# A change to a kernel

A Trainium2 kernel in raw Bass. Each change is traced through the code before it is run; then its result is given, and at the end why.

## The inputs

From the reference program:

~~~python
kernel_name = 'mk_sandwich_d2_jaxref_r8_6951f2'
~~~

The reference program's inputs, by name, type and shape:

~~~text
L0_attn_x: float32 [16, 512, 128]
L0_attn_A: float32 [128]
L0_attn_B: float32 [128, 128]
L0_attn_W: float32 [128, 128]
L0_attn_b: float32 [128]
L0_ffn_n1_w: float32 [128]
L0_ffn_n2_w: float32 [128]
L0_ffn_wq: float32 [128, 128]
L0_ffn_wk: float32 [128, 128]
L0_ffn_wv: float32 [128, 128]
L0_ffn_wo: float32 [128, 128]
L0_ffn_qn_w: float32 [8]
L0_ffn_kn_w: float32 [8]
L0_ffn_gate_w: float32 [4, 128]
L0_ffn_e0_up: float32 [256, 128]
L0_ffn_e0_down: float32 [128, 256]
L0_ffn_e1_w1: float32 [256, 128]
L0_ffn_e1_w2: float32 [256, 128]
L0_ffn_e1_down: float32 [128, 256]
L0_ffn_e2_l1: float32 [256, 128]
L0_ffn_e2_l2: float32 [256, 256]
L0_ffn_e2_l3: float32 [256, 256]
L0_ffn_e2_l4: float32 [128, 256]
L0_ffn_e3_down: float32 [128, 128]
L0_ffn_e3_up: float32 [256, 128]
L0_ffn_e3_out: float32 [128, 256]
L1_attn_Wa_w: float32 [32, 128]
L1_attn_Wa_b: float32 [32]
L1_attn_log_gamma: float32 []
L1_attn_WB_w: float32 [32, 128]
L1_attn_WB_b: float32 [32]
L1_attn_WC_w: float32 [128, 32]
L1_attn_WC_b: float32 [128]
L1_attn_D_skip: float32 [128]
L1_attn_ln_w: float32 [128]
L1_attn_ln_b: float32 [128]
L1_ffn_w_gate: int32 [384, 128]
L1_ffn_w_up: int32 [384, 128]
L1_ffn_w_down: int32 [128, 384]
~~~

## The kernel

This version passes the check below. Parts that the changes do not touch are left out, as marked.

~~~python
import math
from contextlib import ExitStack
import numpy as np
import concourse.bass as bass
from concourse import mybir
F32 = mybir.dt.float32
BF16 = mybir.dt.bfloat16
I32 = mybir.dt.int32
ALU = mybir.AluOpType
ACT = mybir.ActivationFunctionType
AX = mybir.AxisListType
P = 128
B, T, D = 16, 512, 128
NT = T // P
TILES = B * NT
LN_EPS = 1e-5
RMS_EPS = 1.1920929e-07
HEADS, HD = 16, 8
# ... lines 19 to 22 left out
STATE = 32
FREQS = STATE // 2
SLOTS = 6
# ... lines 26 to 35 left out
def constant_table():
# ... lines 37 to 41 left out
    row = np.arange(P)
    same = (row[:, None] // 64 == row[None, :] // 64) & (row[:, None] % PAIRS == row[None, :] % PAIRS)
    put("headmean", same / HD)
    n, f = np.arange(STATE)[:, None], np.arange(FREQS)[None, :]
    turn = 2 * np.pi * ((n * f) % STATE) / STATE
    alt = (-1.0) ** np.arange(STATE)
    re, im = np.cos(turn), -np.sin(turn)
    twice = np.where(f == 0, 1.0, 2.0) / STATE
    dre, dim = np.zeros((P, 2, P)), np.zeros((P, 2, P))
    ire, iim = np.zeros((P, 2, P)), np.zeros((P, 2, P))
    dny, iny = np.zeros((P, 2, 8)), np.zeros((8, 2, P))
    for half in range(2):
        for j in range(4):
            rows, cols = slice(STATE * j, STATE * (j + 1)), slice(FREQS * (4 * half + j), FREQS * (4 * half + j + 1))
            dre[rows, half, cols], dim[rows, half, cols] = re, im
            ire[cols, half, rows], iim[cols, half, rows] = (re * twice).T, (im * twice).T
            dny[rows, half, 4 * half + j] = alt
            iny[4 * half + j, half, rows] = alt / STATE
    put("dft_re", dre.reshape(P, -1)), put("dft_im", dim.reshape(P, -1)), put("dft_ny", dny.reshape(P, -1))
    put("inv_re", ire.reshape(P, -1)), put("inv_im", iim.reshape(P, -1)), put("inv_ny", iny.reshape(8, -1))
# ... lines 62 to 80 stand in the diff
    return max(n, 0) if isinstance(n, int) else n
def in_twos(eng, first, second):
    first(0, 0)
    with eng.Fori(0, B // 2 - 1) as i:
        first(i, 1)
        second(i, 0)
        first(i + 1, 0)
        second(i, 1)
    last = B // 2 - 1
    first(last, 1)
    second(last, 0)
    second(last, 1)
def tiles(buf, b):
    return buf[:, bass.ds(b * NT, NT), :]
def per_tile(stat):
    return stat.unsqueeze(2).to_broadcast([P, NT, D])
def layer_stats(nc, dve, src, stats, moments):
    for t in range(NT):
        nc.vector.bn_stats(stats[:, t, :], src[:, t, :])
    dve.drain()
    for t in range(NT):
        nc.vector.bn_aggr(moments[:, t, :], stats[:, t, :])
    dve.drain()
def build(nc, io):
    with ExitStack() as whole:
        def sb(name, shape, dt=F32, ctx=whole):
            return ctx.enter_context(nc.sbuf_tensor(name, shape, dt))
        X = sb("X", [P, TILES, D])
        XL = sb("XL", [P, TILES, D])
        const = sb("const", [P, NCONST])
        ident = const[:, COLS["ident"][0]:COLS["ident"][1]]
        minus_half = sb("minus_half", [P, 16])
        bank = [whole.enter_context(nc.psum_tensor(f"bank{n}", [P, 512], F32)) for n in range(8)]
# ... lines 114 to 116 left out
        for phase in PHASES:
            with ExitStack() as ctx:
                phase(ctx=ctx, sb=lambda name, shape, dt=F32, ctx=ctx: sb(name, shape, dt, ctx),
                      sem=lambda name, ctx=ctx: ctx.enter_context(nc.semaphore(name)), **common)
def const_part(const, name, rows=P):
    return const[0:rows, COLS[name][0]:COLS[name][1]]
def bcast_rows(ap, n=P):
    return ap.rearrange("(a n) -> a n", a=1).to_broadcast([n, ap.shape[0]])
def column(ap):
    return ap.rearrange("(n a) -> n a", a=1)
def first_layer(nc, io, X, XL, const, ident, minus_half, bank, ctx, sb, sem, scratch):
    BT, WT = sb("s1_BT", [P, P]), sb("s1_WT", [P, P])
    Acol, Arow = sb("s1_A", [P, 1]), sb("s1_Abc", [P, T])
    bias, ones = sb("s1_bias", [1, NT * D]), sb("s1_ones", [1, P])
    stats, moments = sb("s1_stats", [P, NT, 6]), sb("s1_moments", [P, 2, 2, NT, 2])
    ve, rstd = sb("s1_ve", [P, 2, 2, NT]), sb("s1_rstd", [P, 2, 2, NT])
    xl, z = sb("s1_xl", [P, 2, NT, D]), sb("s1_z", [P, 2, NT, D])
    stats2 = sb("s1_stats2", [P, NT, 6])
    xT, h = sb("s1_xT", [P, 2, T]), sb("s1_h", [P, 2, T])
    loaded, x_in = sem("s1_loaded"), [sem(f"s1_x{n}") for n in range(4)]
    filled = sem("s1_filled")
    var1, rstd1, var2, rstd2 = sem("s1_var1"), sem("s1_rstd1"), sem("s1_var2"), sem("s1_rstd2")
    xl_ready, turned, xT_ready, u_ready = sem("s1_xl_ready"), sem("s1_turned"), sem("s1_xT_ready"), sem("s1_u_ready")
    h_ready, y_ready, z_ready, added = sem("s1_h_ready"), sem("s1_y_ready"), sem("s1_z_ready"), sem("s1_added")
    xT_bank, u_bank, y_bank = bank[0:2], bank[2:4], bank[4:6]
    x_dram = io["x"].rearrange("b (t p) f -> p (b t) f", p=P)
    PIECE, LOADS = TILES // 4, 8 * 16
    STAGES, PEELED = 5, 6
    with nc.Block() as block:
        @block.sync
        def _(sp):
            sp.dma_start(const[:, :], io["consts"][:, :]).then_inc(loaded, 16)
            for n in range(4):
                sp.dma_start(X[:, n * PIECE:(n + 1) * PIECE, :], x_dram[:, n * PIECE:(n + 1) * PIECE, :]).then_inc(x_in[n], 16)
                if n == 0:
                    sp.dma_start(BT[:, :], io["BT"][:, :]).then_inc(loaded, 16)
                    sp.dma_start(WT[:, :], io["WT"][:, :]).then_inc(loaded, 16)
                    sp.dma_start(Acol[:, :], column(io["A"])).then_inc(loaded, 16)
                    for t in range(NT):
                        sp.dma_start(bias[:, t * D:(t + 1) * D], io["b"].rearrange("(a f) -> a f", a=1)).then_inc(loaded, 16)
        @block.vector
        def _(dve):
            nc.vector.memset(ones[:, :], 1.0)
            nc.vector.memset(minus_half[:, :], -0.5).then_inc(filled, 1)
            dve.wait_ge(loaded, LOADS)
            nc.vector.tensor_copy(Arow[:, :], Acol[:, :].to_broadcast([P, T]))
            def x_stats(i, p):
                b = 2 * i + p
                if isinstance(b, int):
                    dve.wait_ge(x_in[b * NT // PIECE], 16)
                    if b == PEELED - 1:
                        for n in range(4):
                            dve.wait_ge(x_in[n], 16)
                layer_stats(nc, dve, tiles(X, b), stats, moments[:, p, 0, :, :])
                nc.vector.tensor_scalar(ve[:, p, 0, :], moments[:, p, 0, :, 1], LN_EPS, None, ALU.add).then_inc(var1, 1)
                dve.drain()
            def normalise(i, p):
                b = 2 * i + p
                dve.wait_ge(rstd1, b + 1)
                dve.wait_ge(turned, counted(b - 1))
                for t in range(NT):
                    last = nc.vector.tensor_scalar(xl[:, p, t, :], X[:, b * NT + t, :], moments[:, p, 0, t, 0:1],
                                                   rstd[:, p, 0, t:t + 1], ALU.subtract, ALU.mult)
                last.then_inc(xl_ready, 1)
                dve.drain()
            def scan(i, p):
                b = 2 * i + p
                dve.wait_ge(u_ready, b + 1)
                dve.wait_ge(y_ready, counted(b - 1))
                nc.vector.tensor_tensor_scan(h[:, p, :], Arow[:, :], u_bank[p][:, :], 0.0, ALU.mult, ALU.add).then_inc(h_ready, 1)
            def y_stats(i, p):
                b = 2 * i + p
                dve.wait_ge(y_ready, b + 1)
                layer_stats(nc, dve, y_bank[p][:, :].rearrange("p (t f) -> p t f", t=NT), stats2, moments[:, p, 1, :, :])
                nc.vector.tensor_scalar(ve[:, p, 1, :], moments[:, p, 1, :, 1], LN_EPS, None, ALU.add).then_inc(var2, 1)
                dve.drain()
            def normalise_y(i, p):
                b = 2 * i + p
                dve.wait_ge(rstd2, b + 1)
                dve.wait_ge(added, counted(b - 1))
                for t in range(NT):
                    last = nc.vector.tensor_scalar(z[:, p, t, :], y_bank[p][:, t * P:(t + 1) * P], moments[:, p, 1, t, 0:1],
                                                   rstd[:, p, 1, t:t + 1], ALU.subtract, ALU.mult)
                last.then_inc(z_ready, 1)
                dve.drain()
            pipeline(dve, STAGES, (4, normalise_y), (0, x_stats), (1, normalise), (3, y_stats), (2, scan))
        @block.gpsimd
        def _(pool):
            pool.wait_ge(filled, 1)
            def invert_x(i, p):
                pool.wait_ge(var1, 2 * i + p + 1)
                nc.gpsimd.tensor_tensor(rstd[:, p, 0, :], ve[:, p, 0, :], minus_half[:, 0:NT], ALU.pow).then_inc(rstd1, 1)
            def invert_y(i, p):
                pool.wait_ge(var2, 2 * i + p + 1)
                nc.gpsimd.tensor_tensor(rstd[:, p, 1, :], ve[:, p, 1, :], minus_half[:, 0:NT], ALU.pow).then_inc(rstd2, 1)
            def add(i, p):
                b = 2 * i + p
                pool.wait_ge(z_ready, b + 1)
                nc.gpsimd.tensor_tensor(tiles(X, b), tiles(X, b), z[:, p, :, :], ALU.add).then_inc(added, 1)
            pipeline(pool, STAGES, (4, add), (0, invert_x), (3, invert_y))
        @block.scalar
        def _(act):
            def copy_xT(i, p):
                b = 2 * i + p
                act.wait_ge(turned, b + 1)
                act.wait_ge(u_ready, counted(b - 1))
                nc.scalar.activation(xT[:, p, :], xT_bank[p][:, :], ACT.Copy).then_inc(xT_ready, 1)
            pipeline(act, STAGES, (1, copy_xT))
        @block.tensor
        def _(pe):
            pe.wait_ge(loaded, LOADS)
            pe.wait_ge(filled, 1)
            def turn(i, p):
                b = 2 * i + p
                pe.wait_ge(xl_ready, b + 1)
                pe.wait_ge(xT_ready, counted(b - 1))
                for t in range(NT):
                    last = nc.tensor.transpose(xT_bank[p][:, t * P:(t + 1) * P], xl[:, p, t, :], ident)
                last.then_inc(turned, 1)
            def project(i, p):
                b = 2 * i + p
                pe.wait_ge(xT_ready, b + 1)
                pe.wait_ge(h_ready, counted(b - 1))
                nc.tensor.matmul(u_bank[p][:, :], BT[:, :], xT[:, p, :], start=True, stop=True).then_inc(u_ready, 1)
            def output(i, p):
                b = 2 * i + p
                pe.wait_ge(h_ready, b + 1)
                pe.wait_ge(z_ready, counted(b - 1))
# ... lines 245 to 248 left out
                last.then_inc(y_ready, 1)
            pipeline(pe, STAGES, (3, output), (2, project), (1, turn))
ROWS = SLOTS * HD * 2
SHIFTED = ROWS + 6
def qkv_layer(nc, io, X, XL, const, ident, minus_half, bank, ctx, sb, sem, scratch):
    STAGES = 6
    Wq, Wk, Wv = sb("q_Wq", [P, D]), sb("q_Wk", [P, D]), sb("q_Wv", [P, D])
    cols = sb("q_cols", [P, 4])
    stats, moments = sb("q_stats", [P, NT, 6]), sb("q_moments", [P, 2, NT, 2])
    ve, rstd = sb("q_ve", [P, 2, 2, NT]), sb("q_rstd", [P, 2, 2, NT])
    h, hT = sb("q_h", [P, 2, NT, D]), sb("q_hT", [P, 2, T])
# ... lines 260 to 262 left out
    loaded, filled = sem("q_loaded"), sem("q_filled")
    var1, rstd1, h_ready, turned, hT_ready = sem("q_var"), sem("q_rstd"), sem("q_h_ready"), sem("q_turned"), sem("q_hT_ready")
# ... lines 265 to 271 left out
    with nc.Block() as block:
# ... lines 273 to 292 left out
        def _(dve):
# ... lines 294 to 296 left out
            def x_stats(i, p):
                layer_stats(nc, dve, tiles(X, 2 * i + p), stats, moments[:, p, :, :])
                nc.vector.tensor_scalar(ve[:, p, 0, :], moments[:, p, :, 1], LN_EPS, None, ALU.add)
                nc.vector.tensor_scalar(ve[:, p, 1, :], moments[:, p, :, 1], 1.0 + RMS_EPS, LN_EPS * RMS_EPS, ALU.mult,
                                        ALU.add).then_inc(var1, 1)
                dve.drain()
            def normalise(i, p):
                b = 2 * i + p
                dve.wait_ge(rstd1, b + 1)
                dve.wait_ge(turned, counted(b - 1))
                for t in range(NT):
                    nc.vector.tensor_scalar(XL[:, b * NT + t, :], X[:, b * NT + t, :], moments[:, p, t, 0:1], rstd[:, p, 0, t:t + 1],
                                            ALU.subtract, ALU.mult)
                    last = nc.vector.tensor_scalar(h[:, p, t, :], X[:, b * NT + t, :], moments[:, p, t, 0:1], rstd[:, p, 1, t:t + 1],
                                                   ALU.subtract, ALU.mult)
                last.then_inc(h_ready, 1)
                dve.drain()
# ... lines 314 to 326 left out
        def _(pool):
            def invert(i, p):
                pool.wait_ge(var1, 2 * i + p + 1)
                nc.gpsimd.tensor_tensor(rstd[:, p, :, :], ve[:, p, :, :], minus_half[:, 0:2 * NT].rearrange("p (a t) -> p a t", a=2),
                                        ALU.pow).then_inc(rstd1, 1)
# ... lines 332 to 372 left out
        def _(pe):
            pe.wait_ge(loaded, 96)
            def turn(i, p):
# ... lines 376 to 381 left out
            def project(i, p):
# ... lines 383 to 427 left out
def attention_layer(nc, io, X, XL, const, ident, minus_half, bank, ctx, sb, sem, scratch):
# ... lines 429 to 440 left out
    loaded, prepared = sem("a_loaded"), sem("a_prepared")
# ... lines 442 to 446 left out
    pv_done, outT_ready, turned, ao_ready = sem("a_pv_done"), sem("a_outT_ready"), sem("a_turned"), sem("a_ao_ready")
# ... lines 448 to 471 left out
    with nc.Block() as block:
        @block.sync
        def _(sp):
            sp.dma_start(Wo[:, :], io["WoT"][:, :]).then_inc(loaded, 16)
            sp.wait_ge(prepared, 3)
            def load(b, p):
                for hf in range(2):
# ... lines 479 to 481 left out
                    for par in range(2):
                        src = stack[bass.ds(b, 1), :, :, par * 64:par * 64 + 64, :].rearrange("a c k (d r) n -> (a c) k d r n", r=PAIRS)
                        slot = 0
                        for c in range(3):
                            rows = slice((par * SLOTS + slot) * HD, (par * SLOTS + slot + 3 - c) * HD)
# ... lines 487 to 501 left out
        def _(pe):
            pe.wait_ge(loaded, 16)
            pe.wait_ge(prepared, 5)
            def step(kind, g, k, b, p):
# ... lines 506 to 579 left out
        def _(act):
            act.wait_ge(prepared, 5)
            def step(kind, g, k, b, p):
# ... lines 583 to 600 left out
                if kind == "shift":
# ... lines 602 to 605 left out
                    for part in range(3):
                        for par in range(2):
                            row = ROWS + 3 * par + part
# ... lines 609 to 612 left out
        def _(dve):
# ... lines 614 to 627 left out
            def step(kind, g, k, b, p):
# ... lines 629 to 661 left out
        def _(pool):
            pool.wait_ge(prepared, 5)
            def step(kind, g, k, b, p):
# ... lines 665 to 688 left out
EXPERTS = 4
HC2 = 2
MOE_ORDER = [("up", "e0u", "x", 1, 2), ("up", "e1a", "x", 1, 2), ("up", "e1b", "x", 1, 2), ("up", "e2a", "x", 1, 2),
# ... lines 692 to 697 left out
def expert_layer(nc, io, X, XL, const, ident, minus_half, bank, ctx, sb, sem, scratch):
    STAGES = 6
    W = {name: sb(f"e_{name}", [P, n, HC2 * P if name != "e3a" else P]) for name, n in
# ... lines 701 to 704 left out
    stats, moments = sb("e_stats", [P, NT, 6]), sb("e_moments", [P, NT, 2])
    stats2, moments2 = sb("e_stats2", [P, NT, 6]), sb("e_moments2", [P, 2, NT, 2])
    ve, rstd = sb("e_ve", [P, 2, 2, NT]), sb("e_rstd", [P, 2, 2, NT])
# ... lines 708 to 714 left out
    loaded, filled = sem("e_loaded"), sem("e_filled")
    names = "var1 rstd1 var2 rstd2 xf_ready turned xfT_ready logits_ready logits_taken diff_ready exp_ready up_ready act_done mul_done out_ready out_taken z_ready added"
    (var1, rstd1, var2, rstd2, xf_ready, turned, xfT_ready, logits_ready, logits_taken, diff_ready, exp_ready, up_ready, act_done,
     mul_done, out_ready, out_taken, z_ready, added) = (sem("e_" + x) for x in names.split())
# ... lines 719 to 723 left out
    LOADS = 16 * (len(W) + EXPERTS + 2)
# ... lines 725 to 738 left out
    with nc.Block() as block:
# ... lines 740 to 749 left out
        def _(pe):
            pe.wait_ge(loaded, LOADS)
            def turn(i, p):
# ... lines 753 to 757 left out
                last.then_inc(turned, 1)
# ... lines 759 to 791 left out
            half = MOE_ORDER.index(("out", 1)) + 1
# ... lines 793 to 795 left out
        def _(act):
            act.wait_ge(loaded, LOADS)
            def copy_xfT(i, p):
                b = 2 * i + p
                act.wait_ge(turned, b + 1)
                nc.scalar.activation(xfT[:, p, :], xT_bank[:, :], ACT.Copy, scale=n2w[:, 0:1]).then_inc(xfT_ready, 1)
# ... lines 802 to 817 left out
        def _(pool):
            nc.gpsimd.memset(euler[:, :], math.e)
            pool.drain()
            def invert_x(i, p):
                pool.wait_ge(var1, 2 * i + p + 1)
                nc.gpsimd.tensor_tensor(rstd[:, p, 0, :], ve[:, p, 0, :], minus_half[:, 0:NT], ALU.pow).then_inc(rstd1, 1)
            def exponentials(i, p):
                pool.wait_ge(diff_ready, 2 * i + p + 1)
                nc.gpsimd.tensor_tensor(pr[:, :, :].rearrange("p t e -> p (t e)"), euler[:, :],
                                        part[:, :, :].rearrange("p t e -> p (t e)"), ALU.pow).then_inc(exp_ready, 1)
            def invert_y(i, p):
                pool.wait_ge(var2, 2 * i + p + 1)
                nc.gpsimd.tensor_tensor(rstd[:, p, 1, :], ve[:, p, 1, :], minus_half[:, 0:NT], ALU.pow).then_inc(rstd2, 1)
            def add(i, p):
                b = 2 * i + p
                pool.wait_ge(z_ready, b + 1)
                nc.gpsimd.tensor_tensor(tiles(X, b), tiles(X, b), z[:, p, :, :], ALU.add).then_inc(added, 1)
            pipeline(pool, STAGES, (5, add), (0, invert_x), (2, exponentials), (4, invert_y))
        @block.vector
        def _(dve):
            earlier = const_part(const, "earlier").rearrange("p (i j) -> p i j", i=EXPERTS)
            def f_stats(i, p):
# ... lines 840 to 842 left out
                nc.vector.scalar_tensor_tensor(ve[:, p, 0, :], moments[:, :, 1], RMS_EPS, top[:, :], ALU.add, ALU.add).then_inc(var1, 1)
                dve.drain()
            def scale(i, p):
                b = 2 * i + p
                dve.wait_ge(rstd1, b + 1)
                dve.wait_ge(turned, counted(b - 1))
# ... lines 849 to 902 left out
            def combine(i, p, n_out):
                b, e = 2 * i + p, MOE_OUTS[n_out]
                dve.wait_ge(out_ready, b * EXPERTS + n_out + 1)
                for t in range(NT):
                    acc = XL[:, b * NT + t, MASKED:D]
                    last = nc.vector.scalar_tensor_tensor(acc, out_bank[n_out % 2][:, t * WIDE:(t + 1) * WIDE],
                                                          wts[:, t, e:e + 1], acc, ALU.mult, ALU.add)
                last.then_inc(out_taken, 1)
                dve.drain()
            def y_stats(i, p):
                layer_stats(nc, dve, tiles(XL, 2 * i + p), stats2, moments2[:, p, :, :])
                nc.vector.tensor_scalar(ve[:, p, 1, :], moments2[:, p, :, 1], LN_EPS, None, ALU.add).then_inc(var2, 1)
                dve.drain()
            def normalise_y(i, p):
                b = 2 * i + p
                dve.wait_ge(rstd2, b + 1)
                dve.wait_ge(added, counted(b - 1))
                for t in range(NT):
                    last = nc.vector.tensor_scalar(z[:, p, t, :], XL[:, b * NT + t, :], moments2[:, p, t, 0:1], rstd[:, p, 1, t:t + 1],
                                                   ALU.subtract, ALU.mult)
                last.then_inc(z_ready, 1)
                dve.drain()
# ... lines 925 to 954 stand in the diff
    squares, mag = sb("s3_squares", [P, 2, SETS, T]), sb("s3_mag", [P, SETS, T])
    An, Un, Hn, gn = (sb(f"s3_{x}", [8, SETS, T]) for x in ("An", "Un", "Hn", "gn"))
    two = sb("s3_two", [P, 1])
    by, ends = sb("s3_by", [P, 3, 4, SETS * CHUNKS]), sb("s3_ends", [P, 2, 4, SETS * CHUNKS])
    loaded, gamma_ready = sem("s3_loaded"), sem("s3_gamma")
# ... lines 960 to 965 stand in the diff
            sp.dma_start(WaT[:, :], io["WaT"][:, :]).then_inc(loaded, 16)
            sp.dma_start(WBT[:, :], io["WBT"][:, :]).then_inc(loaded, 16)
            sp.dma_start(WCT[:, :], io["WCT4"][:, :]).then_inc(loaded, 16)
            for n, name in enumerate(("ln_w", "ln_b", "Wa_b4", "WB_b4")):
# ... lines 970 to 1042 stand in the diff
    ny = const_part(const, "dft_ny")
    hp_h = HP[:, :, :, :].rearrange("p (c k) m s -> p c k (m s)", c=2)
    with nc.Block() as block:
        @block.tensor
        def _(pe):
            for n, (src, mat) in enumerate(((a_in, re), (a_in, im), (u_in, re), (u_in, im))):
                for s in range(SETS):
                    for half in range(2):
                        last = nc.tensor.matmul(bank[2 * n + s][:, :], mat[:, half * P:(half + 1) * P], src[:, 2 * s + half, :],
                                                start=(half == 0), stop=(half == 1))
                    last.then_inc(spec_ready, 1)
            for n, src in enumerate((a_in, u_in)):
                for s in range(SETS):
                    pe.wait_ge(spec_taken, 2 * n + s + 1)
                    for half in range(2):
                        last = nc.tensor.matmul(bank[2 * n + s][0:8, :], ny[:, half * 8:half * 8 + 8], src[:, 2 * s + half, :],
                                                start=(half == 0), stop=(half == 1))
                    last.then_inc(spec_ready, 1)
        @block.scalar
        def _(act):
            for n in range(4):
                for s in range(SETS):
                    act.wait_ge(spec_ready, 2 * n + s + 1)
                    dst = A[:, n % 2, s, :] if n < 2 else hp_h[:, n % 2, 0, s * T:(s + 1) * T]
                    nc.scalar.activation(dst, bank[2 * n + s][:, :], ACT.Copy).then_inc(spec_taken, 1)
                if n == 1:
                    act.drain()
                    nc.scalar.activation(squares[:, :, :, :], A[:, :, :, :], ACT.Square).then_inc(squared, 1)
            for n, dst in enumerate((An, Un)):
                for s in range(SETS):
                    act.wait_ge(spec_ready, 8 + 2 * n + s + 1)
                    nc.scalar.activation(dst[:, s, :], bank[2 * n + s][0:8, :], ACT.Copy)
            act.drain()
            nc.scalar.activation(gn[:, :, :], An[:, :, :], ACT.Abs)
            act.wait_ge(mag2_ready, 1)
            nc.scalar.activation(mag[:, :, :], squares[:, 0, :, :], ACT.Sqrt).then_inc(mag_ready, 1)
            act.wait_ge(clamped, 1)
            nc.scalar.activation(mag[:, :, :], mag[:, :, :], ACT.Sigmoid, scale=-2.0, bias=two[:, :])
            nc.scalar.activation(gn[:, :, :], gn[:, :, :], ACT.Sigmoid, scale=-2.0, bias=two[0:8, :]).then_inc(gate_ready, 1)
# ... lines 1082 to 1087 stand in the diff
            dve.wait_ge(mag_ready, 1)
            nc.vector.tensor_scalar(mag[:, :, :], mag[:, :, :], 1e-8, None, ALU.max)
            nc.vector.tensor_scalar(gn[:, :, :], gn[:, :, :], 1e-8, None, ALU.max).then_inc(clamped, 1)
            dve.wait_ge(gate_ready, 1)
            dve.wait_ge(spec_taken, 8)
            for c in range(2):
                nc.vector.tensor_tensor(A[:, c, :, :], A[:, c, :, :], mag[:, :, :], ALU.mult)
            nc.vector.tensor_tensor(An[:, :, :], An[:, :, :], gn[:, :, :], ALU.mult)
            dve.drain()
            for s in range(SETS):
                nc.vector.tensor_tensor_scan(Hn[:, s, :], An[:, s, :], Un[:, s, :], 0.0, ALU.mult, ALU.add)
            Am = A[:, :, :, :].rearrange("p c s (k t) -> p c (s k) t", t=CHUNK)
            M = SETS * CHUNKS
            by_re, by_im, step = by[:, 0, :, :], by[:, 1, :, :], by[:, 2, :, :]
            def times(dst, left_re, left_im, right):
                nc.vector.tensor_tensor(dst[0], left_re, right, ALU.mult)
# ... lines 1104 to 1129 left out
                    nc.vector.tensor_copy(new[:, 2 * c + 1, :, d:], v[2][:, 2 * c + 1])
                nc.vector.tensor_copy(new[:, :, :, 0:d], cur[:, :, :, 0:d])
                dve.drain()
                now, d = 1 - now, 2 * d
            flat = squares[:, :, :, :].rearrange("p c s (k t) -> p c s k t", t=CHUNK)
            hp5 = HP[:, :, :, :].rearrange("p q (s k) t -> p q s k t", s=SETS)
            carry = ends[:, now, :, :].rearrange("p q (s k) -> p q s k", s=SETS)
            n = CHUNKS - 1
            for c in range(2):
                for half, (x, y) in enumerate(((1, 2 * c), (3, 2 - 2 * c))):
                    nc.vector.tensor_tensor(flat[:, half, :, 1:, :], hp5[:, x, :, 1:, :],
                                            carry[:, y, :, 0:n].unsqueeze(3).to_broadcast([P, SETS, n, CHUNK]), ALU.mult)
                dve.drain()
                nc.vector.tensor_tensor(flat[:, 0, :, 1:, :], flat[:, 0, :, 1:, :], flat[:, 1, :, 1:, :],
                                        ALU.subtract if c == 0 else ALU.add)
                dve.drain()
# ... lines 1146 to 1227 stand in the diff
    raw = sb("s4_raw", [P, 3, HIDDEN], I32)
    wg, wu, wd = sb("s4_wg", [P, HIDDEN]), sb("s4_wu", [P, HIDDEN]), sb("s4_wd", [P, HC, D])
    stats, moments = sb("s4_stats", [P, NT, 6]), sb("s4_moments", [P, 2, 2, NT, 2])
    stats2 = sb("s4_stats2", [P, NT, 6])
    ve, rstd = sb("s4_ve", [P, 2, 2, NT]), sb("s4_rstd", [P, 2, 2, NT])
    xl, z = sb("s4_xl", [P, 2, NT, D]), sb("s4_z", [P, 2, NT, D])
    xT, yT = sb("s4_xT", [P, 2, T]), sb("s4_yT", [P, 2, T])
    silu, hid = sb("s4_silu", [P, 2, T]), sb("s4_hid", [P, 2, HC, T])
    loaded, scaled = sem("s4_loaded"), sem("s4_scaled")
    var1, rstd1, var2, rstd2 = sem("s4_var1"), sem("s4_rstd1"), sem("s4_var2"), sem("s4_rstd2")
    xl_ready, turned, xT_ready = sem("s4_xl_ready"), sem("s4_turned"), sem("s4_xT_ready")
    gate_ready, up_ready, silu_ready = sem("s4_gate_ready"), sem("s4_up_ready"), sem("s4_silu_ready")
    hid_ready, yT_ready, yT_copied, y_ready = sem("s4_hid_ready"), sem("s4_yT_ready"), sem("s4_yT_copied"), sem("s4_y_ready")
    z_ready, added, stored = sem("s4_z_ready"), sem("s4_added"), sem("s4_stored")
    xT_bank, yT_bank, y_bank, gate_bank, up_bank = bank[0], bank[1], bank[2:4], bank[4:6], bank[6:8]
    out_dram = io["out"].rearrange("b (t p) f -> p (b t) f", p=P)
    with nc.Block() as block:
        @block.sync
        def _(sp):
            sp.dma_start(raw[:, 0, :], io["w_gateT"][:, :]).then_inc(loaded, 16)
            sp.dma_start(raw[:, 1, :], io["w_upT"][:, :]).then_inc(loaded, 16)
            sp.dma_start(raw[:, 2, :].rearrange("p (c f) -> p c f", c=HC),
                         io["w_downT"].rearrange("(c p) f -> p c f", p=P)).then_inc(loaded, 16)
            with sp.Fori(0, B) as b:
                sp.wait_ge(added, b + 1)
                sp.dma_start(out_dram[:, bass.ds(b * NT, NT), :], tiles(X, b)).then_inc(stored, 16)
            sp.wait_ge(stored, 16 * B)
        @block.vector
        def _(dve):
            dve.wait_ge(loaded, 48)
            scale = float(np.float32(1.0 / 127.0))
            nc.vector.tensor_scalar(wg[:, :], raw[:, 0, :], scale, None, ALU.mult)
            nc.vector.tensor_scalar(wu[:, :], raw[:, 1, :], scale, None, ALU.mult)
            nc.vector.tensor_scalar(wd[:, :, :], raw[:, 2, :].rearrange("p (c f) -> p c f", c=HC), scale, None,
                                    ALU.mult).then_inc(scaled, 1)
            def x_stats(i, p):
                b = 2 * i + p
                layer_stats(nc, dve, tiles(X, b), stats, moments[:, p, 0, :, :])
                nc.vector.tensor_scalar(ve[:, p, 0, :], moments[:, p, 0, :, 1], LN_EPS, None, ALU.add).then_inc(var1, 1)
                dve.drain()
            def normalise(i, p):
                b = 2 * i + p
                dve.wait_ge(rstd1, b + 1)
                dve.wait_ge(turned, counted(b - 1))
                for t in range(NT):
                    last = nc.vector.tensor_scalar(xl[:, p, t, :], X[:, b * NT + t, :], moments[:, p, 0, t, 0:1],
                                                   rstd[:, p, 0, t:t + 1], ALU.subtract, ALU.mult)
                last.then_inc(xl_ready, 1)
                dve.drain()
            def gate(i, p):
                b = 2 * i + p
                dve.wait_ge(yT_ready, counted(b - 1))
                for c in range(HC):
                    dve.wait_ge(silu_ready, HC * b + c + 1)
                    dve.wait_ge(up_ready, HC * b + c + 1)
                    nc.vector.tensor_tensor(hid[:, p, c, :], silu[:, (p + c) % 2, :], up_bank[(p + c) % 2][:, :], ALU.mult).then_inc(hid_ready, 1)
            def y_stats(i, p):
                b = 2 * i + p
                dve.wait_ge(y_ready, b + 1)
                layer_stats(nc, dve, y_bank[p][:, :].rearrange("p (t f) -> p t f", t=NT), stats2, moments[:, p, 1, :, :])
                nc.vector.tensor_scalar(ve[:, p, 1, :], moments[:, p, 1, :, 1], LN_EPS, None, ALU.add).then_inc(var2, 1)
                dve.drain()
            def normalise_y(i, p):
                b = 2 * i + p
                dve.wait_ge(rstd2, b + 1)
                dve.wait_ge(added, counted(b - 1))
                for t in range(NT):
                    last = nc.vector.tensor_scalar(z[:, p, t, :], y_bank[p][:, t * P:(t + 1) * P], moments[:, p, 1, t, 0:1],
                                                   rstd[:, p, 1, t:t + 1], ALU.subtract, ALU.mult)
                last.then_inc(z_ready, 1)
                dve.drain()
            pipeline(dve, STAGES, (5, normalise_y), (0, x_stats), (1, normalise), (4, y_stats), (2, gate))
        @block.gpsimd
        def _(pool):
            def invert_x(i, p):
                pool.wait_ge(var1, 2 * i + p + 1)
                nc.gpsimd.tensor_tensor(rstd[:, p, 0, :], ve[:, p, 0, :], minus_half[:, 0:NT], ALU.pow).then_inc(rstd1, 1)
            def invert_y(i, p):
                pool.wait_ge(var2, 2 * i + p + 1)
                nc.gpsimd.tensor_tensor(rstd[:, p, 1, :], ve[:, p, 1, :], minus_half[:, 0:NT], ALU.pow).then_inc(rstd2, 1)
            def add(i, p):
                b = 2 * i + p
                pool.wait_ge(z_ready, b + 1)
                nc.gpsimd.tensor_tensor(tiles(X, b), tiles(X, b), z[:, p, :, :], ALU.add).then_inc(added, 1)
            pipeline(pool, STAGES, (5, add), (0, invert_x), (4, invert_y))
        @block.scalar
        def _(act):
            def copy_xT(i, p):
                b = 2 * i + p
                act.wait_ge(turned, b + 1)
                act.wait_ge(up_ready, counted(HC * (b - 1)))
                nc.scalar.activation(xT[:, p, :], xT_bank[:, :], ACT.Copy).then_inc(xT_ready, 1)
            def silus(i, p):
                b = 2 * i + p
                for c in range(HC):
                    act.wait_ge(gate_ready, HC * b + c + 1)
                    act.wait_ge(hid_ready, counted(HC * b + c - 1))
                    nc.scalar.activation(silu[:, (p + c) % 2, :], gate_bank[(p + c) % 2][:, :], ACT.Silu).then_inc(silu_ready, 1)
            def copy_yT(i, p):
                b = 2 * i + p
                act.wait_ge(yT_ready, b + 1)
                act.wait_ge(y_ready, counted(b - 1))
                nc.scalar.activation(yT[:, p, :], yT_bank[:, :], ACT.Copy).then_inc(yT_copied, 1)
            pipeline(act, STAGES, (3, copy_yT), (2, silus), (1, copy_xT))
        @block.tensor
        def _(pe):
            pe.wait_ge(scaled, 1)
            def turn(i, p):
# ... lines 1336 to 1340 left out
                last.then_inc(turned, 1)
            def gate_and_up(i, p):
                b = 2 * i + p
                pe.wait_ge(xT_ready, b + 1)
                for c in range(HC):
                    pe.wait_ge(silu_ready, counted(HC * b + c - 1))
                    nc.tensor.matmul(gate_bank[(p + c) % 2][:, :], wg[:, c * P:(c + 1) * P], xT[:, p, :], start=True,
                                     stop=True).then_inc(gate_ready, 1)
                    pe.wait_ge(hid_ready, counted(HC * b + c - 1))
# ... lines 1350 to 1358 left out
            def turn_y(i, p):
                b = 2 * i + p
                pe.wait_ge(yT_copied, b + 1)
                pe.wait_ge(z_ready, counted(b - 1))
                for t in range(NT):
                    last = nc.tensor.transpose(y_bank[p][:, t * P:(t + 1) * P], yT[:, p, t * P:(t + 1) * P], ident)
                last.then_inc(y_ready, 1)
            pipeline(pe, STAGES, (4, turn_y), (3, down), (2, gate_and_up), (1, turn))
def load_only(nc, io, X, XL, const, ident, minus_half, bank, ctx, sb, sem, scratch):
    l = sem("lo_in")
    with nc.Block() as block:
        @block.sync
        def _(sp):
            sp.dma_start(const[:, :], io["consts"][:, :]).then_inc(l, 16)
            sp.dma_start(X[:, :, :], io["x"].rearrange("b (t p) f -> p (b t) f", p=P)).then_inc(l, 16)
# ... lines 1374 to 1377 left out
def store_only(nc, io, X, XL, const, ident, minus_half, bank, ctx, sb, sem, scratch):
    out_done = sem("so_out")
    with nc.Block() as block:
        @block.sync
        def _(sp):
            sp.dma_start(io["out"].rearrange("b (t p) f -> p (b t) f", p=P), X[:, :, :]).then_inc(out_done, 16)
            sp.wait_ge(out_done, 16)
PHASES = [first_layer, qkv_layer, attention_layer, expert_layer, spectral_layer, swiglu_layer]
def laid_out(v):
# ... lines 1387 to 1391 left out
    return {
# ... lines 1393 to 1401 left out
        "WaT": t(a["L1_attn_Wa_w"]), "WBT": t(a["L1_attn_WB_w"]), "WCT4": np.tile(t(a["L1_attn_WC_w"]), (4, 1)),
# ... lines 1403 to 1413 left out
    arrays, io = {}, {}
# ... lines 1415 to 1417 left out
        io[name] = nc.dram_tensor(f"in_{name}", a.shape, _mybir.dt.from_np(a.dtype), kind="ExternalInput").ap()
# ... lines 1419 to 1422 left out
~~~

## The check

Each version is built for the chip and then run in the instruction-level simulator with its race detector on. The run must end, and the outputs must be finite and agree with the reference within bounds. A version can fail by a data race, a semaphore race, a deadlock, NaN or inf, wrong values, a read of memory that it has not written, or a refusal by the build. The simulator fills memory that was never written with NaN and refuses most reads of bytes that still belong to an earlier tile.

## Change 1, to the kernel above

~~~diff
--- before.py
+++ after.py
@@ -62,19 +62,19 @@
     e = np.arange(4)
     put("earlier", np.tile((e[None, :] < e[:, None]).astype(float).reshape(1, 16), (P, 1)))
     return c.astype(np.float32)
-def pipeline(eng, depth, *stages):
-    lead = depth + 1 + (depth + 1) % 2
+def pipeline(eng, depth, *stages, unroll=2):
+    lead = -(-(depth + 1) // unroll) * unroll
     def peeled(step):
         for s, work in stages:
             if 0 <= step - s < B:
-                work((step - s) // 2, (step - s) % 2)
+                work((step - s) // unroll, (step - s) % unroll)
     for step in range(lead):
         peeled(step)
-    with eng.Fori(0, (B - lead) // 2) as i:
-        for odd in range(2):
+    with eng.Fori(0, (B - lead) // unroll) as i:
+        for n in range(unroll):
             for s, work in stages:
-                p = (odd - s) % 2
-                work(i + (lead + odd - s - p) // 2, p)
+                p = (n - s) % unroll
+                work(i + (lead + n - s - p) // unroll, p)
     for step in range(B, B + depth - 1):
         peeled(step)
 def counted(n):
@@ -925,30 +925,16 @@
             pipeline(dve, STAGES, (3, weights), (3, multiply), (3, lambda i, p: combine(i, p, 0)), (5, normalise_y), (0, f_stats),
                      (1, scale), (3, lambda i, p: combine(i, p, 1)), (2, differences), (4, y_stats),
                      (3, lambda i, p: combine(i, p, 2)), (3, lambda i, p: combine(i, p, 3)))
-def staged(eng, first, second, count, unroll):
-    def after(i, p):
-        return (i, p + 1) if p + 1 < unroll else (i + 1, 0)
-    trips = count // unroll
-    first(0, 0)
-    if trips > 1:
-        with eng.Fori(0, trips - 1) as i:
-            for p in range(unroll):
-                first(*after(i, p))
-                second(i, p)
-    for p in range(unroll):
-        if p + 1 < unroll:
-            first(trips - 1, p + 1)
-        second(trips - 1, p)
 CHUNK = 16
 CHUNKS = T // CHUNK
 SETS = 2
 def spectral_layer(nc, io, X, XL, const, ident, minus_half, bank, ctx, sb, sem, scratch):
     WaT, WBT, WCT = sb("s3_WaT", [P, STATE]), sb("s3_WBT", [P, STATE]), sb("s3_WCT", [P, D])
     cols = sb("s3_cols", [P, 6])
-    skip_w, out_b = sb("s3_skip_w", [P, D]), sb("s3_out_b", [P, D])
-    stats, moments = sb("s3_stats", [P, NT, 6]), sb("s3_moments", [P, NT, 2])
-    ve, rstd = sb("s3_ve", [P, 2, NT]), sb("s3_rstd", [P, 2, NT])
-    xn, xnT = sb("s3_xn", [P, NT, D]), sb("s3_xnT", [P, T])
+    skip_w, out_b, ones = sb("s3_skip_w", [P, D]), sb("s3_out_b", [1, NT * D]), sb("s3_ones", [1, P])
+    stats, moments = sb("s3_stats", [P, NT, 6]), sb("s3_moments", [P, 2, NT, 2])
+    ve, rstd = sb("s3_ve", [P, 2, 2, NT]), sb("s3_rstd", [P, 2, 2, NT])
+    xn, xnT = sb("s3_xn", [P, 2, NT, D]), sb("s3_xnT", [P, 2, T])
     a_in, u_in = sb("s3_a", [P, 4, T]), sb("s3_u", [P, 4, T])
     A = sb("s3_A", [P, 2, SETS, T])
     HP = sb("s3_HP", [P, 4, SETS * CHUNKS, CHUNK])
@@ -960,6 +946,7 @@
     var1, rstd1 = sem("s3_var1"), sem("s3_rstd1")
     xn_ready, turned, xnT_ready, au_ready, au_taken = (sem(f"s3_{x}") for x in ("xn_ready", "turned", "xnT_ready", "au_ready", "au_taken"))
     xnT_bank, a_bank, u_bank = bank[0], bank[1], bank[2]
+    LOADS = 16 * (9 + NT)
     with nc.Block() as block:
         @block.sync
         def _(sp):
@@ -970,73 +957,74 @@
                 sp.dma_start(cols[:, n:n + 1], column(io[name])).then_inc(loaded, 16)
             sp.dma_start(cols[:, 4:5], io["log_gamma"].rearrange("(a n) -> a n", a=1).to_broadcast([P, 1])).then_inc(loaded, 16)
             sp.dma_start(skip_w[:, :], bcast_rows(io["D_skip"])).then_inc(loaded, 16)
-            sp.dma_start(out_b[:, :], bcast_rows(io["WC_b"])).then_inc(loaded, 16)
+            for t in range(NT):
+                sp.dma_start(out_b[:, t * D:(t + 1) * D], io["WC_b"].rearrange("(a f) -> a f", a=1)).then_inc(loaded, 16)
         @block.vector
         def _(dve):
-            def moments_of(i, p):
-                b = 4 * i + p
-                layer_stats(nc, dve, tiles(X, b), stats, moments)
-                nc.vector.tensor_scalar(ve[:, 0, :], moments[:, :, 1], LN_EPS, None, ALU.add)
-                nc.vector.tensor_scalar(ve[:, 1, :], moments[:, :, 1], 1.0 + LN_EPS, LN_EPS * LN_EPS, ALU.mult,
+            dve.wait_ge(gamma_ready, 1)
+            def x_stats(i, p):
+                q = p % 2
+                layer_stats(nc, dve, tiles(X, 4 * i + p), stats, moments[:, q, :, :])
+                nc.vector.tensor_scalar(ve[:, q, 0, :], moments[:, q, :, 1], LN_EPS, None, ALU.add)
+                nc.vector.tensor_scalar(ve[:, q, 1, :], moments[:, q, :, 1], 1.0 + LN_EPS, LN_EPS * LN_EPS, ALU.mult,
                                         ALU.add).then_inc(var1, 1)
+                dve.drain()
+            def normalise(i, p):
+                b, q = 4 * i + p, p % 2
                 dve.wait_ge(rstd1, b + 1)
-                dve.wait_ge(turned, b)
-                for t in range(NT):
-                    nc.vector.tensor_scalar(XL[:, b * NT + t, :], X[:, b * NT + t, :], moments[:, t, 0:1], rstd[:, 0, t:t + 1],
+                dve.wait_ge(turned, counted(b - 1))
+                for t in range(NT):
+                    nc.vector.tensor_scalar(XL[:, b * NT + t, :], X[:, b * NT + t, :], moments[:, q, t, 0:1], rstd[:, q, 0, t:t + 1],
                                             ALU.subtract, ALU.mult)
-                    last = nc.vector.tensor_scalar(xn[:, t, :], X[:, b * NT + t, :], moments[:, t, 0:1], rstd[:, 1, t:t + 1],
+                    last = nc.vector.tensor_scalar(xn[:, q, t, :], X[:, b * NT + t, :], moments[:, q, t, 0:1], rstd[:, q, 1, t:t + 1],
                                                    ALU.subtract, ALU.mult)
                 last.then_inc(xn_ready, 1)
                 dve.drain()
             def times_gamma(i, p):
                 if p == 3:
                     dve.wait_ge(au_taken, i + 1)
-                    if isinstance(i, int):
-                        dve.wait_ge(gamma_ready, 1)
                     nc.vector.tensor_scalar(a_in[:, i, :], a_in[:, i, :], cols[:, 5:6], None, ALU.mult)
-            dve.wait_ge(gamma_ready, 1)
-            staged(dve, moments_of, times_gamma, B, 4)
+            pipeline(dve, 4, (1, normalise), (0, x_stats), (3, times_gamma), unroll=4)
         @block.gpsimd
         def _(pool):
             def invert(i, p):
-                b = 4 * i + p
-                pool.wait_ge(var1, b + 1)
-                nc.gpsimd.tensor_tensor(rstd[:, :, :], ve[:, :, :], minus_half[:, 0:2 * NT].rearrange("p (a t) -> p a t", a=2),
+                q = p % 2
+                pool.wait_ge(var1, 4 * i + p + 1)
+                nc.gpsimd.tensor_tensor(rstd[:, q, :, :], ve[:, q, :, :], minus_half[:, 0:2 * NT].rearrange("p (a t) -> p a t", a=2),
                                         ALU.pow).then_inc(rstd1, 1)
-            staged(pool, invert, lambda i, p: None, B, 4)
+            pipeline(pool, 4, (0, invert), unroll=4)
         @block.scalar
         def _(act):
-            act.wait_ge(loaded, 160)
+            act.wait_ge(loaded, LOADS)
             nc.scalar.activation(cols[:, 5:6], cols[:, 4:5], ACT.Sigmoid).then_inc(gamma_ready, 1)
             def copy_xnT(i, p):
                 b = 4 * i + p
                 act.wait_ge(turned, b + 1)
-                act.wait_ge(au_ready, b)
-                nc.scalar.activation(xnT[:, :], xnT_bank[:, :], ACT.Identity, scale=cols[:, 0:1], bias=cols[:, 1:2]).then_inc(xnT_ready, 1)
+                act.wait_ge(au_ready, counted(b - 1))
+                nc.scalar.activation(xnT[:, p % 2, :], xnT_bank[:, :], ACT.Identity, scale=cols[:, 0:1], bias=cols[:, 1:2]).then_inc(xnT_ready, 1)
             def take(i, p):
                 if p == 3:
                     act.wait_ge(au_ready, 4 * i + 4)
                     nc.scalar.activation(u_in[:, i, :], u_bank[:, :], ACT.Identity, bias=cols[:, 3:4])
                     nc.scalar.activation(a_in[:, i, :], a_bank[:, :], ACT.Tanh, bias=cols[:, 2:3]).then_inc(au_taken, 1)
-            staged(act, copy_xnT, take, B, 4)
+            pipeline(act, 4, (2, take), (1, copy_xnT), unroll=4)
         @block.tensor
         def _(pe):
-            pe.wait_ge(loaded, 160)
+            pe.wait_ge(loaded, LOADS)
             def turn(i, p):
                 b = 4 * i + p
                 pe.wait_ge(xn_ready, b + 1)
                 pe.wait_ge(xnT_ready, b)
                 for t in range(NT):
-                    last = nc.tensor.transpose(xnT_bank[:, t * P:(t + 1) * P], xn[:, t, :], ident)
+                    last = nc.tensor.transpose(xnT_bank[:, t * P:(t + 1) * P], xn[:, p % 2, t, :], ident)
                 last.then_inc(turned, 1)
             def project(i, p):
-                b = 4 * i + p
-                pe.wait_ge(xnT_ready, b + 1)
+                pe.wait_ge(xnT_ready, 4 * i + p + 1)
                 pe.wait_ge(au_taken, i)
                 rows = slice(STATE * p, STATE * (p + 1))
-                nc.tensor.matmul(a_bank[rows, :], WaT[:, :], xnT[:, :], start=True, stop=True)
-                nc.tensor.matmul(u_bank[rows, :], WBT[:, :], xnT[:, :], start=True, stop=True).then_inc(au_ready, 1)
-            staged(pe, turn, project, B, 4)
+                nc.tensor.matmul(a_bank[rows, :], WaT[:, :], xnT[:, p % 2, :], start=True, stop=True)
+                nc.tensor.matmul(u_bank[rows, :], WBT[:, :], xnT[:, p % 2, :], start=True, stop=True).then_inc(au_ready, 1)
+            pipeline(pe, 4, (2, project), (1, turn), unroll=4)
     spec_ready, spec_taken, squared, mag2_ready = sem("s3_spec_ready"), sem("s3_spec_taken"), sem("s3_squared"), sem("s3_mag2")
     mag_ready, clamped, gate_ready = sem("s3_mag_ready"), sem("s3_clamped"), sem("s3_gate")
     re, im = const_part(const, "dft_re"), const_part(const, "dft_im")
@@ -1082,6 +1070,7 @@
         @block.vector
         def _(dve):
             nc.vector.memset(two[:, :], 2.0)
+            nc.vector.memset(ones[:, :], 1.0)
             nc.vector.memset(HP[:, :, :, :].rearrange("p (c k) m s -> p c k (m s)", c=2)[:, :, 1, :], 0.0)
             dve.wait_ge(squared, 1)
             nc.vector.tensor_tensor(squares[:, 0, :, :], squares[:, 0, :, :], squares[:, 1, :, :], ALU.add).then_inc(mag2_ready, 1)
@@ -1146,82 +1135,80 @@
                 nc.vector.tensor_tensor(hp5[:, 2 * c, :, 1:, :], hp5[:, 2 * c, :, 1:, :], flat[:, 0, :, 1:, :], ALU.add)
                 dve.drain()
     hT = sb("s3_hT", [P, 2, T])
-    y, z, skip = sb("s3_y", [P, NT, D]), sb("s3_z", [P, 2, NT, D]), sb("s3_skip", [P, 2, NT, D])
-    stats2, moments2 = sb("s3_stats2", [P, NT, 6]), sb("s3_moments2", [P, NT, 2])
+    y, z, skip = (sb(f"s3_{x}", [P, 2, NT, D]) for x in ("y", "z", "skip"))
+    stats2, moments2 = sb("s3_stats2", [P, NT, 6]), sb("s3_moments2", [P, 2, NT, 2])
     h_ready, h_taken, y_ready, y_taken = (sem(f"s3_{x}") for x in ("h_ready", "h_taken", "y_ready", "y_taken"))
     skip_ready, var2, rstd2, z_ready, added = (sem(f"s3_{x}") for x in ("skip_ready", "var2", "rstd2", "z_ready", "added"))
     ire, iim, iny = const_part(const, "inv_re"), const_part(const, "inv_im"), const_part(const, "inv_ny", 8)
-    h_bank = bank[0:2]
-    y_bank = bank[2:4]
-    none = lambda i, p: None
+    h_bank, y_bank = bank[0:2], bank[2:4]
     with nc.Block() as block:
         @block.tensor
         def _(pe):
             def states(i, p):
-                if p % 4:
-                    return
                 half = p // 4
-                lhs = slice(half * P, (half + 1) * P)
-                pe.wait_ge(h_taken, 2 * i + half)
-                nc.tensor.matmul(h_bank[half][:, :], ire[:, lhs], hp_h[:, 0, 0, bass.ds(i * T, T)], start=True, stop=False)
-                nc.tensor.matmul(h_bank[half][:, :], iim[:, lhs], hp_h[:, 1, 0, bass.ds(i * T, T)], start=False, stop=False)
-                nc.tensor.matmul(h_bank[half][:, :], iny[:, lhs], Hn[:, i, :], start=False, stop=True).then_inc(h_ready, 1)
+                if p % 4 == 0:
+                    lhs = slice(half * P, (half + 1) * P)
+                    pe.wait_ge(h_taken, counted(2 * i + half - 1))
+                    nc.tensor.matmul(h_bank[half][:, :], ire[:, lhs], hp_h[:, 0, 0, bass.ds(i * T, T)], start=True, stop=False)
+                    nc.tensor.matmul(h_bank[half][:, :], iim[:, lhs], hp_h[:, 1, 0, bass.ds(i * T, T)], start=False, stop=False)
+                    nc.tensor.matmul(h_bank[half][:, :], iny[:, lhs], Hn[:, i, :], start=False, stop=True).then_inc(h_ready, 1)
             def output(i, p):
                 b, j, half = 8 * i + p, p % 4, p // 4
-                if j == 0:
-                    pe.wait_ge(h_taken, 2 * i + half + 1)
-                pe.wait_ge(y_taken, b)
+                pe.wait_ge(h_taken, 2 * i + half + 1)
+                pe.wait_ge(y_taken, counted(b - 1))
                 rows = slice(STATE * j, STATE * (j + 1))
-                for t in range(NT):
-                    last = nc.tensor.matmul(y_bank[0][:, t * P:(t + 1) * P], hT[rows, half, t * P:(t + 1) * P], WCT[rows, :],
-                                            start=True, stop=True)
+                nc.tensor.matmul(y_bank[p % 2][:, :], ones[:, :], out_b[:, :], start=True, stop=False)
+                for t in range(NT):
+                    last = nc.tensor.matmul(y_bank[p % 2][:, t * P:(t + 1) * P], hT[rows, half, t * P:(t + 1) * P], WCT[rows, :],
+                                            start=False, stop=(t == NT - 1))
                 last.then_inc(y_ready, 1)
-            staged(pe, states, output, B, 8)
+            pipeline(pe, 4, (1, output), (0, states), unroll=8)
         @block.scalar
         def _(act):
             def take(i, p):
-                if p % 4:
-                    return
                 half = p // 4
-                act.wait_ge(h_ready, 2 * i + half + 1)
-                act.wait_ge(y_ready, 8 * i + 4 * half)
-                nc.scalar.activation(hT[:, half, :], h_bank[half][:, :], ACT.Copy).then_inc(h_taken, 1)
-            staged(act, take, none, B, 8)
+                if p % 4 == 0:
+                    act.wait_ge(h_ready, 2 * i + half + 1)
+                    act.wait_ge(y_ready, counted(8 * i + 4 * half - 4))
+                    nc.scalar.activation(hT[:, half, :], h_bank[half][:, :], ACT.Copy).then_inc(h_taken, 1)
+            pipeline(act, 4, (0, take), unroll=8)
         @block.gpsimd
         def _(pool):
             def skips(i, p):
                 b = 8 * i + p
-                if not (isinstance(b, int) and b == 0):
-                    pool.wait_ge(y_taken, b - 1)
-                nc.gpsimd.tensor_tensor(skip[:, p % 2, :, :], tiles(XL, b), skip_w[:, :].unsqueeze(1).to_broadcast([P, NT, D]), ALU.mult)
-                pool.drain()
-                nc.gpsimd.tensor_tensor(skip[:, p % 2, :, :], skip[:, p % 2, :, :], out_b[:, :].unsqueeze(1).to_broadcast([P, NT, D]),
-                                        ALU.add).then_inc(skip_ready, 1)
+                pool.wait_ge(y_taken, counted(b - 1))
+                nc.gpsimd.tensor_tensor(skip[:, p % 2, :, :], tiles(XL, b), skip_w[:, :].unsqueeze(1).to_broadcast([P, NT, D]),
+                                        ALU.mult).then_inc(skip_ready, 1)
+            def invert(i, p):
+                pool.wait_ge(var2, 8 * i + p + 1)
+                nc.gpsimd.tensor_tensor(rstd[:, p % 2, 1, :], ve[:, p % 2, 1, :], minus_half[:, 0:NT], ALU.pow).then_inc(rstd2, 1)
             def add(i, p):
                 b = 8 * i + p
-                pool.wait_ge(var2, b + 1)
-                nc.gpsimd.tensor_tensor(rstd[:, 1, :], ve[:, 1, :], minus_half[:, 0:NT], ALU.pow).then_inc(rstd2, 1)
                 pool.wait_ge(z_ready, b + 1)
                 nc.gpsimd.tensor_tensor(tiles(X, b), tiles(X, b), z[:, p % 2, :, :], ALU.add).then_inc(added, 1)
-            staged(pool, skips, add, B, 8)
+            pipeline(pool, 4, (0, skips), (2, invert), (3, add), unroll=8)
         @block.vector
         def _(dve):
-            def tail(i, p):
-                b = 8 * i + p
+            def add_skip(i, p):
+                b, q = 8 * i + p, p % 2
                 dve.wait_ge(y_ready, b + 1)
                 dve.wait_ge(skip_ready, b + 1)
-                nc.vector.tensor_tensor(y[:, :, :], y_bank[0][:, :].rearrange("p (t f) -> p t f", t=NT), skip[:, p % 2, :, :],
+                nc.vector.tensor_tensor(y[:, q, :, :], y_bank[q][:, :].rearrange("p (t f) -> p t f", t=NT), skip[:, q, :, :],
                                         ALU.add).then_inc(y_taken, 1)
                 dve.drain()
-                layer_stats(nc, dve, y, stats2, moments2)
-                nc.vector.tensor_scalar(ve[:, 1, :], moments2[:, :, 1], LN_EPS, None, ALU.add).then_inc(var2, 1)
+                layer_stats(nc, dve, y[:, q, :, :], stats2, moments2[:, q, :, :])
+                nc.vector.tensor_scalar(ve[:, q, 1, :], moments2[:, q, :, 1], LN_EPS, None, ALU.add).then_inc(var2, 1)
+                dve.drain()
+            def normalise_y(i, p):
+                b, q = 8 * i + p, p % 2
                 dve.wait_ge(rstd2, b + 1)
-                for t in range(NT):
-                    last = nc.vector.tensor_scalar(z[:, p % 2, t, :], y[:, t, :], moments2[:, t, 0:1], rstd[:, 1, t:t + 1],
+                dve.wait_ge(added, counted(b - 1))
+                for t in range(NT):
+                    last = nc.vector.tensor_scalar(z[:, q, t, :], y[:, q, t, :], moments2[:, q, t, 0:1], rstd[:, q, 1, t:t + 1],
                                                    ALU.subtract, ALU.mult)
                 last.then_inc(z_ready, 1)
                 dve.drain()
-            staged(dve, none, tail, B, 8)
+            pipeline(dve, 4, (2, add_skip), (3, normalise_y), unroll=8)
 def swiglu_layer(nc, io, X, XL, const, ident, minus_half, bank, ctx, sb, sem, scratch):
     HC = HIDDEN // P
     STAGES = 6
~~~

### Trace

1. The hunks in order.
   - `pipeline` gains `unroll` and new `lead`, `p` and index formulas.
   - `staged` goes.
   - `moments`, `ve`, `rstd`, `xn`, `xnT` gain a depth of 2. `out_b` becomes [1, 512], and `ones` [1, 128] is new.
   - `LOADS = 16 * (9 + NT)`, with four `out_b` DMAs.
   - The first block runs unrolled by 4 on xnT_bank, a_bank and u_bank (banks 0, 1, 2).
   - The second block gains a memset of `ones`.
   - `y`, `moments2` and y_bank (banks 2, 3) are doubled.
   - The last block runs unrolled by 8. The bias moves from Pool into a K=1 matmul.

2. `pipeline` with the default. Depth 5 gave 6 + 0 = 6 and still gives 6. Depth 6 gave 7 + 1 = 8 and now gives ceil(7/2)*2 = 8. Old phases keep their schedule.
   - Unroll 4: lead 8, peeled steps 0..7, two trips (steps 8..15), tail 16..18. For s=1, n=0: p=3, index i+(8-1-3)//4 = i+1, so b=7 at step 8. For s=3, n=2: p=3, index i+1, b=7 at step 10.
   - Unroll 8: lead 8, one trip, tail 16..18. For s=1, n=0: p=7, index i+0, b=7. For s=0, n=0: p=0, i+1, b=8.
   - The last stage-3 work is b=15 at step 18. No batch is skipped or repeated.

3. Loads. WaT, WBT, WCT make 3, the four columns 7, log_gamma 8, skip_w 9, `out_b` four more: 13. 13*16 = 208 = LOADS. ACT and PE wait for that total, DVE waits on `gamma_ready`, which follows it.

4. First block, buffers. Could x_stats(b) overwrite ve[q] or moments[q] of b-2?
   - DVE runs normalise(b-1) first, which waits `rstd1` >= b, so Pool has finished batches up to b-1; normalise(b-2) was drained.
   - invert(b) writes rstd[q] after `var1` >= b+1, posted after normalise(b-2).
   - xn[q] is rewritten after `turned` >= b-1, which covers turn(b-2). For b=2 that is 1, the turn of batch 0.
   - copy_xnT(b) waits `au_ready` >= b-1, covering project(b-2), the last reader of xnT[q].
   - turn(b) waits `xnT_ready` >= b, so the single bank 0 has been copied out.

5. First block, a and u banks. project(4) waits `au_taken` >= 1. The take of batch 3 stands at ACT step 5 and needs `au_ready` 4, posted by project(3) at PE step 5; project(4) is at PE step 6. For i=3 the wait is 3, posted by the take of batch 11. times_gamma(3) at DVE step 6 waits `au_taken` >= 1 and needs nothing DVE does later. `gamma_ready` is met at the top of the DVE stream, replacing the removed inner wait. The circle does not close on itself.

6. New operands. `ones` is written by the DVE memset in the middle block and read by PE only in the next `nc.Block()`. Does that boundary order it? The same boundary carries `Hn` and `HP` from DVE to PE, so `ones` rests on the crossing those need. `out_b` was counted in step 3. The product [1,128] by [1,512] fills [128,512] fp32, exactly one 2 KiB bank.

7. Bias accumulation. `ones` uses start=True over the whole bank, then four 128-column matmuls with start=False. The Trainium skill (PSUM page) says the first clears the bits and sets those of its columns, and later ones add where set. For t=0..3 every column therefore holds bias plus product. The old code gave each slice start=True; that would have erased the bias, and it is gone.

8. Row tiles. `ones` sits at partition 0, while `hT[rows, ...]` starts at 32*j. For b=1, j=1: can the K=1 matmul in row group 0 and the K=32 matmuls in row group 1 be in the same bank together? The PSUM page warns that TensorE writes from different row tiles into one bank x quadrant collide on silicon. The printed code has no wait between them. Against that, the TensorE page states that matmuls start and complete in program order, so the values add in order. This place stays open: a hazard on silicon, and its treatment by the race detector is not shown by any line.

9. Last block, PE and ACT. Group m=2i+half. states waits `h_taken` >= m-1, the take of m-2 from the same h_bank. take waits `y_ready` >= 4m-4; for m=2 that is 4, all outputs of group 0, the readers of hT[half 0]. output(8) waits `h_taken` >= 3, which is take m=2. output(b) waits `y_taken` >= b-1, so bank b%2 was read for b-2. For b=15 the wait is 14.

10. Last block, Pool and DVE at step s.
    - skips(s) waits `y_taken` >= s-1, given by add_skip(s-2) at DVE step s, whose own needs are skips(s-2) and output(s-2).
    - invert(s-2) waits `var2` from that same add_skip.
    - normalise_y(s-3) needs invert(s-3), Pool step s-1, and `added` >= s-4, Pool step s-2.
    - add(s-3) follows normalise_y(s-3).
    - No member waits on a later one. At s=3, DVE does add_skip(1) then normalise_y(0), and Pool does skips(3), invert(1), add(0).

11. Reuse there. y[q] and moments2[q] of b-2 are read by normalise_y(b-2) at DVE step b+1 and drained before add_skip(b) at b+2. ve[q] was consumed because normalise_y(b-2) waited `rstd2` >= b-1. rstd[q, 1] is rewritten after `var2` >= b+1, later than that reader. z[q] waits `added` >= b-1. skip[q] waits the DVE read through `y_taken`. Each closes by a count or by the drain.

12. Weighing. Indices, counts, operands and buffer ages all close. The riskiest new access is the `ones` matmul followed by `hT[rows, ...]` into the same y_bank; the accumulation itself is settled by start=True then start=False and in-order completion, while the row-tile collision remains possible. If there is a failure, it should be reported as a PSUM conflict. The forecast leans towards a pass with finite, matching values.

Verdict before the run: it passes the check (chance of passing: 75 in 100).

### Result

The version failed with a data race.

~~~text
PsumBankConflict: PSUM bank conflict (core 0): PE WRITE(bank3) and the earlier PE WRITE(bank3) both use PSUM bank 3, partitions 0-31, and nothing orders them: the earlier instruction is PE instruction #6033 and engine PE is only synchronized with PE instructions through #6027. PSUM collision: two Tensor Engine matmuls from different row tiles (stationary operands at SBUF partitions 0 and 32, tiling mode 32x128) write the same PSUM bank quadrant (partitions 0-127 and 0-127) without ordering. The PE array runs different row tiles of one tiling mode concurrently; on trn2 this is NRT error 1004 (PSUM_COLLISION) at 4 or more fp32 columns per matmul and silently wrong sums at 1-2 columns.
Prior Instruction I-10316 :  PE Matmult wait:S[s3_y_taken]>=0 out=[dt.float32@bank3_set:[[512, 128], [1, 512]]] in=[dt.float32@s3_out_b_set:[[512, 1], [1, 512]], dt.float32@s3_ones_set:[[128, 1], [1, 128]]] start_tensor_calc=True stop_tensor_calc=False tile_size=(32, 128) tile_position=(0, 0) 
Current Instruction I-10317 :  PE Matmult out=[dt.float32@bank3_set:[[512, 128], [1, 128]]] in=[dt.float32@s3_WCT_set+4096:[[128, 32], [1, 128]], dt.float32@s3_hT_set+32768:[[1024, 32], [1, 128]]] start_tensor_calc=False stop_tensor_calc=False tile_size=(32, 128) tile_position=(32, 0) 
~~~

## Trying a fix

Step 8 found this: #6033 is `output(1)`'s bias matmul, operands at partition 0, and the current instruction reads `hT` and `WCT` at 32, both writing bank3. The repair can put each bias operand in its batch's row tile, `STATE * j`, keeping the accumulation.

~~~diff
--- before.py
+++ after.py
@@ -932,5 +932,5 @@
     WaT, WBT, WCT = sb("s3_WaT", [P, STATE]), sb("s3_WBT", [P, STATE]), sb("s3_WCT", [P, D])
     cols = sb("s3_cols", [P, 6])
-    skip_w, out_b, ones = sb("s3_skip_w", [P, D]), sb("s3_out_b", [1, NT * D]), sb("s3_ones", [1, P])
+    skip_w, out_b, ones = sb("s3_skip_w", [P, D]), sb("s3_out_b", [P, NT * D]), sb("s3_ones", [P, P])
     stats, moments = sb("s3_stats", [P, NT, 6]), sb("s3_moments", [P, 2, NT, 2])
     ve, rstd = sb("s3_ve", [P, 2, 2, NT]), sb("s3_rstd", [P, 2, 2, NT])
@@ -959,5 +959,5 @@
             sp.dma_start(skip_w[:, :], bcast_rows(io["D_skip"])).then_inc(loaded, 16)
             for t in range(NT):
-                sp.dma_start(out_b[:, t * D:(t + 1) * D], io["WC_b"].rearrange("(a f) -> a f", a=1)).then_inc(loaded, 16)
+                sp.dma_start(out_b[:, t * D:(t + 1) * D], bcast_rows(io["WC_b"])).then_inc(loaded, 16)
         @block.vector
         def _(dve):
@@ -1158,5 +1158,6 @@
                 pe.wait_ge(y_taken, counted(b - 1))
                 rows = slice(STATE * j, STATE * (j + 1))
-                nc.tensor.matmul(y_bank[p % 2][:, :], ones[:, :], out_b[:, :], start=True, stop=False)
+                one = slice(STATE * j, STATE * j + 1)
+                nc.tensor.matmul(y_bank[p % 2][:, :], ones[one, :], out_b[one, :], start=True, stop=False)
                 for t in range(NT):
                     last = nc.tensor.matmul(y_bank[p % 2][:, t * P:(t + 1) * P], hT[rows, half, t * P:(t + 1) * P], WCT[rows, :],
~~~

All five matmuls of a batch now start at the same operand partition, so they share one row tile. The next batch in that bank uses another tile, but its `y_taken` wait follows the DVE read and thus `y_ready`. Four DMAs still make 208, and the free size per partition of both tensors is unchanged. The new risk is a one-row operand at partitions 32, 64 and 96, or a fault hidden later; both look small. Chance of passing: 88 in 100.

The patched version passed the check.

The run confirms the cause of the try. Taking both bias operands at `STATE * j` cures the fault on the simulator, though the patched version was not run on a chip. It adds no wait and gives up no part of the change: the bias stays in the accumulation group, and `out_b` is now loaded into 128 partitions instead of one. The three hunks were tested together only, and the printed lines show no other place to mend.

## Why change 1 failed

The deciding rule is in the message and on the Trainium skill's PSUM page: TensorE writes from different row tiles of one tiling mode into one bank and quadrant need ordering, which queue order does not supply. Before the change Pool added the bias, so each batch wrote its bank from one row tile, and `pe.wait_ge(y_taken, b)` parted the batches. A chip would be harmed: the page reports error 1004 at 4 or more fp32 columns, and these matmuls write 512 and 128.

The trace in hindsight. Step 8 picked the right pair, b=1 and j=1 with row groups 0 and 1, called it a hazard on silicon and noted that no printed wait separates them. It then set against this that matmuls "start and complete in program order, so the values add in order". Completion order does not stop two row tiles from writing one bank at the same time, and the TensorE page itself describes such tiles overlapping.

The PSUM page gives the collision as measured, so leaving the place open was not warranted. The remark that the detector's treatment "is not shown by any line" replaced the chip's rule with a doubt about the checker. Step 12 repeated the mistake: it relied again on in-order completion and leaned towards a pass. Step 7's accumulation argument is right about the bits but assumes ordered writes.

The code showed enough: in the failing version `ones` is [1, P], so its row tile is always 0, while `rows` starts at 32, 64 or 96 for three batches in four.

To carry over. When a matmul is added to an accumulation group, compare the start partitions of its operands with those of the group's other matmuls: different row tiles of one tiling mode must not write one PSUM bank quadrant at the same time. Either give the operands the same row tile, as the patch does, or put a wait or an explicit drain between the writes; in-order completion on TensorE replaces neither.
